# A change to a kernel

A Trainium2 kernel in Tile for eight cores. Each change is traced through the code before it is run; then its result is given, and at the end why.

## The inputs

From the reference program:

~~~python
kernel_name = 'mk_early_fusion_d1_tok_img768_r4_5a510f'
~~~

The reference program's inputs, by name, type and shape, before any split over the cores:

~~~text
x: bfloat16 [32, 3, 96, 96]
txt: bfloat16 [32, 77, 192]
L0_tok_offset_w: bfloat16 [512, 3, 16, 16]
L0_tok_offset_b: bfloat16 [512]
L0_tok_dconv_w: bfloat16 [192, 3, 16, 16]
L0_tok_bn_gamma: bfloat16 [192]
L0_tok_bn_beta: bfloat16 [192]
L0_attn_W_qkv: bfloat16 [192, 576]
L0_attn_b_qkv: bfloat16 [576]
L0_ffn_slots: bfloat16 [64, 192]
L0_ffn_scale: bfloat16 [64]
L0_ffn_fc1_weight: bfloat16 [64, 192, 768]
L0_ffn_fc1_bias: bfloat16 [64, 768]
L0_ffn_fc2_weight: bfloat16 [64, 768, 192]
L0_ffn_fc2_bias: bfloat16 [64, 192]
L0_ffn_norm_weight: bfloat16 [192]
~~~

## The kernel

This version passes the check below.

~~~python
import numpy as np
import ml_dtypes
import concourse.bass as bass
from concourse import mybir
BF = mybir.dt.bfloat16
F32 = mybir.dt.float32
I32 = mybir.dt.int32
ACT = mybir.ActivationFunctionType
ALU = mybir.AluOpType
AX = mybir.AxisListType
ENG = mybir.EngineType
GROUPS = [list(range(8))]
CORES = ("core_a", "core_b", "hbm")
NB = 4
R = 2
XP = 100
TXT = 77
IMG = 36
T = IMG + TXT
D = 192
EPS = 1e-5
LOGEXP = "natural_log_exp_and_others"
GELU = "gelu_and_others"
def input_shard_spec():
    return {
        "x": (CORES, None, None, None),
        "txt": (CORES, None, None),
        "L0_ffn_fc1_weight": (CORES, None, None),
        "L0_ffn_fc1_bias": (CORES, None),
        "L0_ffn_fc2_weight": (CORES, None, None),
        "L0_ffn_fc2_bias": (CORES, None),
    }
C_ID, C_MASK, C_SEL, C_NSEL, C_PERM = 0, 128, 128 + T, 128 + T + 96, 128 + T + 192
C_END = C_PERM + T + 1
def _constants():
    real = np.array([(i % 6) * 6 + i // 6 for i in range(IMG)] + list(range(IMG, T)))
    t, s = real[:, None], real[None, :]
    mask = np.where(s >= t, np.float32(0.99) ** np.maximum(s - t, 0).astype(np.float32), 0.0) / np.sqrt(np.float32(D))
    c = np.zeros((128, C_END), dtype=np.float32)
    c[:, :128] = np.eye(128)
    c[:T, C_MASK:C_MASK + T] = mask
    for b in range(NB):
        for ho in range(6):
            for q in range(4):
                c[b * 32 + ho * 4 + q, C_SEL + q * 24 + ho * 4 + b] = 1.0
    c[:, C_NSEL:C_NSEL + 96] = -c[:, C_SEL:C_SEL + 96]
    c[np.arange(T), C_PERM + real] = 1.0
    return c.astype(ml_dtypes.bfloat16)
def kernel(tc, ins, outs):
    nc = tc.nc
    V, S, P, G = nc.vector, nc.scalar, nc.tensor, nc.gpsimd
    out = outs[0]
    x, txt = ins["x"], ins["txt"]
    consts_d = nc.inline_tensor(_constants(), name="consts")
    with tc.tile_pool(name="sb", bufs=1) as sb, \
            tc.tile_pool(name="wk", bufs=4) as wk, \
            tc.tile_pool(name="ps", bufs=1, space=bass.MemoryType.PSUM) as ps, \
            tc.manual_schedule(engines={ENG.Activation, ENG.DVE, ENG.PE, ENG.SP, ENG.Pool}):
        def bank(n=512, dt=F32, parts=128, name="t"):
            return ps.tile([parts, n], dt, name=name, tag="t", bufs=3)
        def one(tag, n=512, parts=128):
            return ps.tile([parts, n], F32, name=tag, tag=tag)
        S.preload_act_table_set(LOGEXP)
        cst = sb.tile([128, C_END], BF, name="cst")
        nc.scalar.dma_start(out=cst[:, 0:128], in_=consts_d[:, 0:128])
        ow = sb.tile([128, 4, 768], BF, name="ow")
        for i, eng in enumerate((nc.sync, nc.scalar)):
            eng.dma_start(out=ow[:, 2 * i:2 * i + 2, :],
                          in_=ins["L0_tok_offset_w"][i * 256:(i + 1) * 256].rearrange("(q o) c h w -> o q (c h w)", q=2))
        ident = cst[:, 0:128]
        mask = cst[:T, C_MASK:C_MASK + T]
        sel = cst[:, C_SEL:C_SEL + 96]
        nsel = cst[:, C_NSEL:C_NSEL + 96]
        perm = cst[:T, C_PERM:C_PERM + T + 1]
        st = sb.tile([128, 3, 768], BF, name="st")
        V.memset(st[:, 0:2], 0.0)
        G.memset(st[:, 2:3], 0.0)
        for b in range(NB):
            eng = (nc.sync, G)[b % 2]
            p0 = b * 32
            xb = x[b].rearrange("c h w -> c (h w)")
            src = bass.AP(tensor=xb.tensor, offset=xb[0:1, 2 * 96:2 * 96 + 1].offset, ap=[[384, 22], [9216, 3], [1, 768]])
            eng.dma_start(out=st[p0 + 1:p0 + 23], in_=src)
        xe = x.rearrange("b c h w -> b c (h w)")
        nc.sync.dma_start(out=st[0:128:32, :, 192:768], in_=xe[:, :, 0:576])
        G.dma_start(out=st[23:128:32, :, 0:576], in_=xe[:, :, 90 * 96:96 * 96])
        zt = sb.tile([128, 512], BF, name="zt")
        V.memset(zt[:], 0.0)
        owT = sb.tile([97, 8, 512], BF, name="owT")
        nc.sync.dma_start(out=cst[:, 128:], in_=consts_d[:, 128:])
        nc.sync.dma_start(out=owT[96:97, 0, :], in_=ins["L0_tok_offset_b"].rearrange("(a n) -> a n", a=1))
        dw = sb.tile([96, 2, 768], BF, name="dw")
        nc.sync.dma_start(out=dw[:], in_=ins["L0_tok_dconv_w"].rearrange("(h o) c y x -> o h (c y x)", h=2))
        txs = sb.tile([TXT, NB, D], BF, name="txs")
        G.dma_start(out=txs[:], in_=txt.rearrange("b t d -> t b d"))
        slots = sb.tile([64, D], BF, name="slots")
        G.dma_start(out=slots[:], in_=ins["L0_ffn_slots"][:, :])
        sscale = sb.tile([64, 1], BF, name="sscale")
        G.dma_start(out=sscale[:], in_=ins["L0_ffn_scale"].rearrange("(s a) -> s a", a=1))
        wq = sb.tile([97, 2, 576], BF, name="wq")
        nc.sync.dma_start(out=wq[:96], in_=ins["L0_attn_W_qkv"].rearrange("(h p) n -> p h n", h=2))
        nc.sync.dma_start(out=wq[96:97, 0, :], in_=ins["L0_attn_b_qkv"].rearrange("(a n) -> a n", a=1))
        htok = sb.tile([T, NB, D], BF, name="htok")
        nc.sync.dma_start(out=htok[IMG:T], in_=txt.rearrange("b t d -> t b d"))
        gb = sb.tile([96, 2, 2], BF, name="gb")
        nc.sync.dma_start(out=gb[:, 0, :], in_=ins["L0_tok_bn_gamma"].rearrange("(h p) -> p h", h=2))
        nc.sync.dma_start(out=gb[:, 1, :], in_=ins["L0_tok_bn_beta"].rearrange("(h p) -> p h", h=2))
        nw = sb.tile([T, D], BF, name="nw")
        nc.sync.dma_start(out=nw[:], in_=ins["L0_ffn_norm_weight"].rearrange("(a n) -> a n", a=1).to_broadcast([T, D]))
        b2 = sb.tile([8, D], BF, name="b2")
        nc.sync.dma_start(out=b2[:], in_=ins["L0_ffn_fc2_bias"][:, :])
        w1 = sb.tile([97, 8, 2, 768], BF, name="w1")
        w2 = sb.tile([128, 8, 6, D], BF, name="w2")
        nc.sync.dma_start(out=w1[96:97, :, 0, :], in_=ins["L0_ffn_fc1_bias"].rearrange("(a s) n -> a s n", a=1))
        for s in range(8):
            nc.sync.dma_start(out=w1[:96, s], in_=ins["L0_ffn_fc1_weight"][s].rearrange("(h p) o -> p h o", h=2))
        for s in range(8):
            nc.sync.dma_start(out=w2[:, s], in_=ins["L0_ffn_fc2_weight"][s].rearrange("(p j) o -> p j o", j=6))
        epsv = sb.tile([128, 8], F32, name="epsv")
        eps_at = {}
        def const(val):
            if val not in eps_at:
                eps_at[val] = len(eps_at)
                V.memset(epsv[:, eps_at[val]:eps_at[val] + 1], val)
            return eps_at[val]
        SQ = float(np.sqrt(192.0))
        for val in (0.0, -1.0, EPS, EPS * EPS / (1 + EPS), D * EPS, float(np.log(SQ))):
            const(val)
        def rsqrt(dst, src, eps, np_, gain=1.0):
            i, g = const(eps), const(0.0 if gain == 1.0 else float(np.log(gain)))
            S.activation(dst, src, ACT.Ln, bias=epsv[:np_, i:i + 1])
            S.activation(dst, dst, ACT.Exp, scale=-0.5, bias=epsv[:np_, g:g + 1])
        def keep_warm(n, cols=512, tag="sacc0"):
            w = one(tag)
            for _ in range(n):
                P.matmul(w[:, 0:cols], zt[:, 0:128], zt[:, 0:cols], start=True, stop=True, skip_group_check=True)
        ones = sb.tile([T, 128], BF, name="ones")
        V.memset(ones[:], 1.0)
        onef = sb.tile([128, 1], F32, name="onef")
        V.memset(onef[:], 1.0)
        XD = sb.tile([128, 8, 3, XP], BF, name="XD")
        YD = sb.tile([128, 7, 3, XP], BF, name="YD")
        XY = sb.tile([128, 7, 3, XP], BF, name="XY")
        for t_ in (XD, YD):
            f = t_[:].rearrange("p r c w -> p (r c) w")
            V.memset(f[:, :, 0:R], 0.0)
            V.memset(f[:, :, R + 95:XP], 0.0)
        xT = sb.tile([97, 6, 2, 4, 24], BF, name="xT")
        G.memset(xT[96:97, :, 0, 0, :], 1.0)
        ofz = sb.tile([128, 4, 6, 128], BF, name="ofz")
        G.memset(ofz[:], 0.0)
        dwr = sb.tile([96, 2, 768], BF, name="dwr")
        for h in range(2):
            G.tensor_copy(dwr[:, h].rearrange("o (y c x) -> o y c x", c=3, y=16),
                          dw[:, h].rearrange("o (c y x) -> o y c x", c=3, y=16))
        xh = sb.tile([97, 2, NB, T], BF, name="xh")
        G.memset(xh[96:97, 0], 1.0)
        yr = sb.tile([97, 8, 2, 8, NB], BF, name="yr")
        G.memset(yr[96:97, :, 0], 1.0)
        wT = sb.tile([96, 8, D], BF, name="wT")
        qT = sb.tile([96, 2, NB, T], BF, name="qT")
        kT = sb.tile([96, 2, NB, T], BF, name="kT")
        s1 = sb.tile([TXT, 2, NB], F32, name="s1")
        v1 = sb.tile([TXT, NB], F32, name="v1")
        g1 = sb.tile([TXT, NB], F32, name="g1")
        n1 = sb.tile([TXT, NB], F32, name="n1")
        junk = sb.tile([T, D], BF, name="junk")
        xt1 = sb.tile([TXT, NB, D], BF, name="xt1")
        ssq = sb.tile([64, 1], F32, name="ssq")
        sj = sb.tile([64, D], BF, name="sj")
        sl = sb.tile([64, D], BF, name="sl")
        slT = sb.tile([96, 2, 64], BF, name="slT")
        b2a = sb.tile([128, 8], BF, name="b2a")
        b2b = sb.tile([64, 8], BF, name="b2b")
        nws = sb.tile([T, D], BF, name="nws")
        def conv_weights(k4):
            pt = bank(1024, BF)
            for k in range(4):
                for h in range(2):
                    P.transpose(pt[:96, k * 192 + h * 96:k * 192 + h * 96 + 96],
                                dwr[:, h, (k4 * 4 + k) * 96:(k4 * 4 + k + 1) * 96], ident[:96, :96])
            S.copy(wT[:, k4 * 4:k4 * 4 + 4].rearrange("p k o -> p (k o)"), pt[:96, :768])
        def text_stats(b):
            S.activation(junk[:TXT], txs[:, b], ACT.Square, accum_out=s1[:, 1, b:b + 1])
            S.activation(junk[:TXT], txs[:, b], ACT.Copy, accum_out=s1[:, 0, b:b + 1])
        def text_var():
            V.tensor_scalar(n1[:], s1[:, 0], -1.0 / D, None, op0=ALU.mult)
            V.tensor_mul(v1[:], n1[:], n1[:])
            V.scalar_tensor_tensor(v1[:], s1[:, 1], 1.0 / D, v1[:], op0=ALU.mult, op1=ALU.subtract)
            V.tensor_scalar(ssq[:], ssq[:], 1e-10, None, op0=ALU.max)
        def text_rstd():
            rsqrt(g1[:], v1[:], EPS, TXT)
            rsqrt(ssq[:], ssq[:], 0.0, 64)
        def text_bias():
            V.tensor_mul(n1[:], n1[:], g1[:])
            V.tensor_mul(ssq[:], ssq[:], sscale[:])
        def text_norm():
            for b in range(NB):
                S.activation(xt1[:, b], txs[:, b], ACT.Identity, scale=g1[:, b:b + 1], bias=n1[:, b:b + 1])
            S.activation(sl[:], slots[:], ACT.Copy, scale=ssq[:])
            S.mul(nws[:], nw[:], float((1.0 + EPS) ** -0.5))
        def text_transpose():
            pt = bank(1024, BF)
            for h in range(2):
                for b in range(NB):
                    o0 = (h * NB + b) * 78
                    P.transpose(pt[:96, o0:o0 + TXT], xt1[:, b, h * 96:(h + 1) * 96], ident[:TXT, :TXT])
            S.copy(xh[:96, :, :, IMG:T], pt[:96, 0:8 * 78].rearrange("p (h b t) -> p h b t", h=2, b=NB)[:, :, :, 0:TXT])
            pt = bank(1024, BF)
            for h in range(2):
                P.transpose(pt[:96, h * 64:h * 64 + 64], sl[:, h * 96:(h + 1) * 96], ident[:64, :64])
            P.transpose(pt[:, 128:136], b2[:, 0:128], ident[:8, :8])
            P.transpose(pt[:64, 136:144], b2[:, 128:192], ident[:8, :8])
            S.copy(slT[:].rearrange("p h s -> p (h s)"), pt[:96, 0:128])
            S.copy(b2a[:], pt[:, 128:136])
            S.copy(b2b[:], pt[:64, 136:144])
        def text_qk(which):
            dst = (qT, kT)[which]
            for h in range(2):
                pq = bank(NB * TXT, parts=96)
                for c in range(2):
                    kk = 97 - c
                    o0 = which * D + h * 96
                    P.matmul(pq[:], wq[:kk, c, o0:o0 + 96], xh[:kk, c, :, IMG:T], start=c == 0, stop=c == 1)
                S.copy(dst[:, h, :, IMG:T], pq[:].rearrange("p (b t) -> p b t", b=NB))
        keep_warm(5)
        owr = sb.tile([128, 4, 768], BF, name="owr")
        for o in range(4):
            V.tensor_copy(owr[:, o].rearrange("o (y c x) -> o y c x", c=3, y=16),
                          ow[:, o].rearrange("o (c y x) -> o y c x", c=3, y=16))
        owp = []
        for o in range(4):
            owp.append(bank(1024, BF) if o < 3 else ps.tile([128, 1024], BF, name="owp3", tag="off0"))
            for k in range(8):
                P.transpose(owp[o][:96, k * 128:(k + 1) * 128], owr[:, o, k * 96:(k + 1) * 96], ident)
        def offset_weights(o):
            (V.tensor_copy if o % 2 else S.copy)(owT[:96, :, o * 128:(o + 1) * 128],
                                                 owp[o][:96, :].rearrange("p (k o) -> p k o", k=8))
        for o in range(3):
            offset_weights(o)
        def spread(t4):
            return t4[:].rearrange("p w h (y c x) -> p (h y) c w x", y=2, c=3)
        def win(t, r0, c0):
            return t[:, r0:r0 + 4, :, c0:c0 + 96].rearrange("p y c (w x) -> p y c w x", w=6)
        sacc = [one("sacc%d" % i) for i in range(3)]
        def accumulate(pr, first, last, m):
            for wo in range(6):
                for kh in range(2):
                    slot = (wo % 2) * 2 + kh
                    P.matmul(sacc[wo // 2][:96, slot * 96:slot * 96 + 96], pr[:, wo, kh, :], m,
                             start=first and slot == 0, stop=last, skip_group_check=True)
        pr0 = sb.tile([128, 6, 2, 96], BF, name="pr0")
        str_ = st[:].rearrange("p c (r w x) -> p r c w x", r=8, w=6)
        stv = st[:].rearrange("p c (r w) -> p c r w", r=8)
        for k in range(4):
            V.tensor_copy(spread(pr0)[:, k], str_[:, R + k])
        keep_warm(4, tag="off1")
        accumulate(pr0, True, False, sel)
        keep_warm(3, tag="off1")
        offset_weights(3)
        text_stats(0)
        text_stats(1)
        for i in (1, 0, 2):
            (V.tensor_copy if i == 1 else S.copy)(
                xT[:96, 2 * i:2 * i + 2].rearrange("p a b c d -> p (a b c d)"), sacc[i][:96, 0:384])
        V.tensor_sub(YD[:, :, :, R:R + 96].rearrange("p r c w -> p c r w"), stv[:, :, 1:8], stv[:, :, 0:7])
        V.tensor_sub(XD[:, :, :, R:R + 95].rearrange("p r c w -> p c r w"), stv[:, :, :, 1:96], stv[:, :, :, 0:95])
        V.tensor_copy(XD[:, :, :, R - 1:R].rearrange("p r c w -> p c r w"), stv[:, :, :, 0:1])
        V.tensor_scalar(XD[:, :, :, R + 95:R + 96].rearrange("p r c w -> p c r w"), stv[:, :, :, 95:96], -1.0, None, op0=ALU.mult)
        V.tensor_sub(XY[:, :, :, 0:XP - 1], XD[:, 1:8, :, 0:XP - 1], XD[:, 0:7, :, 0:XP - 1])
        offp = [one("off0"), one("off1")]
        d = sb.tile([128, 2, 384], BF, name="d")
        def offsets_out(qo):
            for wo in range(6):
                P.matmul(offp[wo // 4][:, (wo % 4) * 128:(wo % 4 + 1) * 128], ofz[:, qo, wo, :], ident,
                         start=qo == 0 and wo % 4 == 0, stop=qo == 3, skip_group_check=True)
        for qo in range(4):
            pt = bank(144)
            k = 0
            for q in range(4):
                for kh in range(2):
                    kk = 97 if k == 0 else 96
                    P.matmul(pt[:], owT[:kk, k, qo * 128:(qo + 1) * 128], xT[:kk, :, kh, q, :],
                             start=k == 0, stop=k == 7)
                    k += 1
            if qo:
                offsets_out(qo - 1)
            S.copy(ofz[:, qo].rearrange("p w (b h q) -> p w h b q", b=4, h=8)[:, :, 0:6, :, qo],
                   pt[:].rearrange("p (w h b) -> p w h b", w=6, h=6))
        offsets_out(3)
        dv = d[:].rearrange("p y (k w j) -> p y k w j", k=4, w=6)
        for yx in range(2):
            S.copy(dv[:, yx, :, 0:4], offp[0][:, 0:512].rearrange("p (w k j y) -> p y k w j", w=4, k=4, j=16)[:, yx])
            V.tensor_copy(dv[:, yx, :, 4:6], offp[1][:, 0:256].rearrange("p (w k j y) -> p y k w j", w=2, k=4, j=16)[:, yx])
        rp = sb.tile([128, 4, 2, 384], BF, name="rp")
        V.tensor_scalar(rp[:, 0], d[:], 0.0, 1.0, op0=ALU.max, op1=ALU.min)
        V.tensor_scalar(rp[:, 1], d[:], 0.0, -1.0, op0=ALU.min, op1=ALU.max)
        m1 = const(-1.0)
        S.activation(rp[:, 2], d[:], ACT.Relu, bias=epsv[:, m1:m1 + 1])
        S.activation(rp[:, 3], d[:], ACT.Relu, scale=-1.0, bias=epsv[:, m1:m1 + 1])
        far = sb.tile([128, 2], F32, name="far")
        both = sb.tile([128, 2, 384], BF, name="both")
        bjunk = sb.tile([128, 2, 384], BF, name="bjunk")
        bprod = sb.tile([128, 384], BF, name="bprod")
        def far_flags():
            V.tensor_add(both[:], rp[:, 2], rp[:, 3])
            S.activation(bjunk[:], both[:], ACT.Relu, bias=epsv[:, m1:m1 + 1], accum_out=far[:, 1:2])
        def far_both():
            V.tensor_mul(bprod[:], both[:, 0], both[:, 1])
            S.activation(bjunk[:, 0], bprod[:], ACT.Copy, accum_out=far[:, 0:1])
        fs = sb.tile([1, 2], F32, name="fs")
        fi = sb.tile([1, 1], I32, name="fi")
        def far_level():
            pt = bank(2, parts=1)
            P.matmul(pt[:], onef[:], far[:], start=True, stop=True)
            V.tensor_scalar(fs[:], pt[:], 0.0, None, op0=ALU.is_gt)
            V.scalar_tensor_tensor(fi[:], fs[:, 1:2], 2.0, fs[:, 0:1], op0=ALU.mult, op1=ALU.add)
        def text_rest():
            text_stats(2)
            text_stats(3)
            S.activation(sj[:], slots[:], ACT.Square, accum_out=ssq[:])
        gaps = {0: text_rest, 2: lambda: conv_weights(0), 4: lambda: conv_weights(1), 6: far_flags, 7: far_both,
                8: text_var, 9: text_rstd, 12: far_level, 13: lambda: (text_bias(), text_norm())}
        shift = [0, -1, 1, -2]
        wgt = sb.tile([128, 4, 4, 384], BF, name="wgt")
        def cross(i, j):
            return win(XY, R + shift[i], R + shift[j]), wgt[:, i, j, :], (i == 3) != (j == 3)
        def weights(i, j0, j1):
            V.tensor_mul(wgt[:, i, j0:j1], rp[:, j0:j1, 1, :], rp[:, i, 0, :].unsqueeze(1).to_broadcast([128, j1 - j0, 384]))
        def product(eng, term, name):
            img, w, neg = term
            pr = wk.tile([128, 6, 2, 96], BF, name=name, bufs=2 if eng is G else 4)
            wb = w.rearrange("p (k w x) -> p k w x", k=4, w=6).unsqueeze(2).to_broadcast([128, 4, 3, 6, 16])
            eng.tensor_mul(spread(pr), img, wb)
            return pr, nsel if neg else sel
        xs_ = [(win(XD, R, R + shift[j]), rp[:, j, 1, :], j == 3) for j in range(4)]
        ys_ = [(win(YD, R + shift[j], R), rp[:, j, 0, :], j == 3) for j in range(4)]
        on_pool = [ys_[1], ys_[2], ys_[3], cross(1, 2), cross(2, 1)]
        on_vec = [xs_[0], xs_[1], ys_[0], (0, 0, 4), cross(0, 0), cross(0, 1), xs_[2], xs_[3], cross(0, 2), cross(0, 3),
                  (1, 0, 4), (2, 0, 2), cross(1, 0), cross(1, 1), cross(1, 3), (3, 0, 2), cross(2, 0), cross(3, 0), cross(3, 1)]
        tv, tp, n = 0.0, 0.0, 0
        pooled = []
        def feed_pool(count):
            nonlocal tp
            for _ in range(count):
                tp += 2.45
                pooled.append((tp, product(G, on_pool.pop(0), "prp")))
        def drain_pool(now):
            while pooled and pooled[0][0] <= now:
                pr, m = pooled.pop(0)[1]
                accumulate(pr, False, False, m)
        feed_pool(2)
        for item in on_vec:
            if len(item) == 3 and isinstance(item[0], int):
                weights(*item)
                tv += 0.9
                continue
            tv += 0.68
            pr, m = product(V, item, "pr")
            drain_pool(tv)
            accumulate(pr, False, False, m)
            if on_pool and len(pooled) < 2 and (len(on_pool) == 3 or n >= 10):
                feed_pool(1)
            if n in gaps:
                gaps[n]()
            n += 1
        assert not on_pool
        drain_pool(1e9)
        level = nc.values_load(fi[0:1, 0:1], min_val=0, max_val=3)
        with tc.If(level > 0):
            for i in (2, 3):
                weights(i, 2, 4)
            for i in (2, 3):
                for j in (2, 3):
                    pr, m = product(V, cross(i, j), "pr")
                    accumulate(pr, False, i == 3 and j == 3, m)
        sT = sb.tile([96, 6, 2, 4, 24], BF, name="sT")
        for i in range(3):
            (V.tensor_copy if i == 1 else S.copy)(
                sT[:, 2 * i:2 * i + 2].rearrange("p a b c d -> p (a b c d)"), sacc[i][:96, 0:384])
        yp = bank(288, parts=96)
        for h in range(2):
            for k in range(8):
                P.matmul(yp[:, h * 144:(h + 1) * 144], wT[:, k, h * 96:(h + 1) * 96],
                         sT[:, :, k % 2, k // 2, :], start=k == 0, stop=k == 7)
        bst = sb.tile([96, 12], F32, name="bst")
        bsr = sb.tile([96, 8, 12], F32, name="bsr")
        for h in range(2):
            V.bn_stats(bst[:, h * 6:(h + 1) * 6], yp[:, h * 144:(h + 1) * 144])
        text_transpose()
        for which in range(2):
            text_qk(which)
        keep_warm(6, tag="sacc0")
        with tc.collective(replica_groups=GROUPS, shared_outs=[bsr[:]], sems=1) as cc:
            inc = cc.remote_dma_broadcast_einops(bsr[:], bst[:], remote_sem=cc.sems[0], repeat="R p f -> S p R f")
            cc.wait_inc(cc.sems[0], inc, acquire=[bsr[:]])
        mv = sb.tile([96, 2, 2], F32, name="mv")
        for h in range(2):
            V.bn_aggr(mv[:, h], bsr[:, :, h * 6:(h + 1) * 6])
        bsc = sb.tile([96, 2], F32, name="bsc")
        bbi = sb.tile([96, 2], F32, name="bbi")
        rsqrt(bsc[:], mv[:, :, 1], EPS, 96)
        S.preload_act_table_set(GELU)
        V.tensor_mul(bsc[:], bsc[:], gb[:, 0, :])
        V.tensor_mul(bbi[:], mv[:, :, 0], bsc[:])
        V.tensor_sub(bbi[:], gb[:, 1, :], bbi[:])
        hT = sb.tile([96, 2, NB, IMG], BF, name="hT")
        for h in range(2):
            S.activation(hT[:, h].rearrange("p b i -> p i b"), yp[:, h * 144:(h + 1) * 144].rearrange("p (i b) -> p i b", b=NB),
                         ACT.Gelu, bias=bbi[:, h:h + 1], scale=bsc[:, h:h + 1])
        S.preload_act_table_set(LOGEXP)
        NI = NB * IMG
        sm = bank(NI, parts=96)
        for h in range(2):
            P.matmul(sm[:], ones[:96, :96], hT[:, h], start=h == 0, stop=h == 1)
        keep_warm(3, tag="sacc1")
        xc = sb.tile([96, 2, NI], BF, name="xc")
        sq = sb.tile([96, 2, NI], BF, name="sq")
        for h in range(2):
            V.scalar_tensor_tensor(xc[:, h], sm[:], -1.0 / D, hT[:, h].rearrange("p b t -> p (b t)"), op0=ALU.mult, op1=ALU.add)
        V.tensor_mul(sq[:], xc[:], xc[:])
        vr = bank(NI, parts=96)
        for h in range(2):
            P.matmul(vr[:], ones[:96, :96], sq[:, h], start=h == 0, stop=h == 1)
        pt = bank(1024, BF)
        for b in range(NB):
            for h in range(2):
                P.transpose(pt[:IMG, b * D + h * 96:b * D + h * 96 + 96], hT[:, h, b, :], ident[:96, :96])
        keep_warm(2, tag="sacc1")
        rs = sb.tile([96, NI], F32, name="rs")
        rsqrt(rs[:], vr[:], D * EPS, 96, SQ)
        S.copy(htok[0:IMG].rearrange("p b d -> p (b d)"), pt[:IMG, 0:NB * D])
        for h in range(2):
            V.tensor_mul(xh[:96, h, :, 0:IMG], xc[:, h].rearrange("p (b t) -> p b t", b=NB),
                         rs[:].rearrange("p (b t) -> p b t", b=NB))
        for which, dst in ((0, qT), (1, kT)):
            pq = bank(2 * NI, parts=96)
            for h in range(2):
                for c in range(2):
                    kk = 97 - c
                    o0 = which * D + h * 96
                    P.matmul(pq[:, h * NI:(h + 1) * NI], wq[:kk, c, o0:o0 + 96], xh[:kk, c, :, 0:IMG], start=c == 0, stop=c == 1)
            (S.copy if which else V.tensor_copy)(dst[:, :, :, 0:IMG], pq[:].rearrange("p (h b t) -> p h b t", h=2, b=NB))
        pairs = ((0, 1), (2, 3))
        v = sb.tile([T, NB, D], BF, name="v")
        pp = sb.tile([T, NB, T], BF, name="pp")
        for pr2, bs in enumerate(pairs):
            pv = one("sacc%d" % (1 + pr2), 384, T)
            for i, b in enumerate(bs):
                for c in range(2):
                    kk = 97 - c
                    P.matmul(pv[:, i * D:(i + 1) * D], xh[:kk, c, b, :], wq[:kk, c, 384:576], start=c == 0, stop=c == 1)
            scp = bank(2 * T, parts=T)
            for i, b in enumerate(bs):
                for c in range(2):
                    P.matmul(scp[:, i * T:(i + 1) * T], kT[:, c, b, :], qT[:, c, b, :], start=c == 0, stop=c == 1)
            S.copy(v[:, bs[0]:bs[0] + 2].rearrange("p b d -> p (b d)"), pv[:])
            V.tensor_mul(pp[:, bs[0]:bs[0] + 2], scp[:].rearrange("p (b s) -> p b s", b=2),
                         mask.unsqueeze(1).to_broadcast([T, 2, T]))
        h2p = [one("off0", parts=T), one("off1", parts=T)]
        for pr2, bs in enumerate(pairs):
            for i, b in enumerate(bs):
                o = h2p[pr2][:, i * D:(i + 1) * D]
                P.matmul(o, ident[:T, :T], htok[:, b, :], start=True, stop=False)
                P.matmul(o, pp[:, b, :], v[:, b, :], start=False, stop=True)
        keep_warm(8, tag="sacc1")
        h2 = sb.tile([T, NB, D], BF, name="h2")
        st2 = sb.tile([T, NB, 6], F32, name="st2")
        mv2 = sb.tile([T, NB, 2], F32, name="mv2")
        g2 = sb.tile([T, NB], F32, name="g2")
        xn = sb.tile([T, NB, D], BF, name="xn")
        tok = sb.tile([T, NB, D], BF, name="tok")
        nrm = sb.tile([T, NB], F32, name="nrm")
        tokT = sb.tile([96, 2, NB, T], BF, name="tokT")
        def hp(b):
            return h2p[b // 2][:, (b % 2) * D:(b % 2 + 1) * D]
        for bs in pairs:
            for b in bs:
                V.bn_stats(st2[:, b], hp(b))
                V.bn_aggr(mv2[:, b], st2[:, b])
            rsqrt(g2[:, bs[0]:bs[0] + 2], mv2[:, bs[0]:bs[0] + 2, 1], EPS * EPS / (1 + EPS), T)
        for bs in pairs:
            for b in bs:
                V.tensor_scalar(xn[:, b], hp(b), mv2[:, b, 0:1], g2[:, b:b + 1], op0=ALU.subtract, op1=ALU.mult)
                V.tensor_mul(xn[:, b], xn[:, b], nws[:])
                S.activation(junk[:], xn[:, b], ACT.Square, accum_out=nrm[:, b:b + 1])
        lst = [bank(2 * T, parts=64) for _ in range(2)]
        lts = [one("sacc0", 256, T), one("sacc2", 256, T)]
        dm = sb.tile([64, NB], F32, name="dm")
        dg = sb.tile([64, NB, 64], BF, name="dg")
        for pr2, bs in enumerate(pairs):
            bb = slice(bs[0], bs[0] + 2)
            V.tensor_scalar(nrm[:, bb], nrm[:, bb], 1e-10, None, op0=ALU.max)
            rsqrt(nrm[:, bb], nrm[:, bb], 0.0, T)
            pt = bank(1024, BF)
            for i, b in enumerate(bs):
                V.tensor_scalar(tok[:, b], xn[:, b], nrm[:, b:b + 1], None, op0=ALU.mult)
                for h in range(2):
                    o0 = (h * 2 + i) * 114
                    P.transpose(pt[:96, o0:o0 + T], tok[:, b, h * 96:(h + 1) * 96], ident[:T, :T])
            S.copy(tokT[:, :, bb, :], pt[:96, 0:4 * 114].rearrange("p (h b t) -> p h b t", h=2, b=2)[:, :, :, 0:T])
            for c in range(2):
                P.matmul(lst[pr2][:], slT[:, c, :], tokT[:, c, bb, :], start=c == 0, stop=c == 1)
            for b in bs:
                for c in range(2):
                    P.matmul(lts[0][:, b * 64:(b + 1) * 64], tokT[:, c, b, :], slT[:, c, :], start=b == 0 and c == 0, stop=False,
                             skip_group_check=True)
            V.tensor_reduce(dm[:, bb], lst[pr2][:].rearrange("p (b t) -> p b t", b=2), axis=AX.X, op=ALU.max, negate=True)
            V.tensor_mul(dg[:, bb], ident[:64, :64].unsqueeze(1).to_broadcast([64, 2, 64]),
                         dm[:, bb].unsqueeze(2).to_broadcast([64, 2, 64]))
            for b in bs:
                P.matmul(lts[0][:, b * 64:(b + 1) * 64], ones[:64, :T], dg[:, b, :], start=False, stop=b == NB - 1,
                         skip_group_check=True)
            for b in bs:
                for c in range(2):
                    P.matmul(lts[1][:, b * 64:(b + 1) * 64], tokT[:, c, b, :], slT[:, c, :], start=c == 0, stop=c == 1)
        de = sb.tile([T, NB, 64], BF, name="de")
        S.activation(de[:].rearrange("p b s -> p (b s)"), lts[0][:], ACT.Exp)
        dsp = bank(256, parts=96)
        P.matmul(dsp[:], ones[:T, :96], de[:].rearrange("p b s -> p (b s)"), start=True, stop=True)
        yps = bank(512, parts=96)
        for h in range(2):
            for b in range(NB):
                o0 = (h * NB + b) * 64
                P.matmul(yps[:, o0:o0 + 64], xn[:, b, h * 96:(h + 1) * 96], de[:, b, :], start=True, stop=True)
        dsr = sb.tile([96, 256], F32, name="dsr")
        S.activation(dsr[:], dsp[:], ACT.Ln)
        S.activation(dsr[:], dsr[:], ACT.Exp, scale=-1.0)
        ys = sb.tile([96, 8, 2, 8, NB], BF, name="ys")
        for h in range(2):
            V.tensor_mul(ys[:, :, h].rearrange("p S s b -> p b S s"),
                         yps[:, h * 256:(h + 1) * 256].rearrange("p (b S s) -> p b S s", b=NB, S=8),
                         dsr[:].rearrange("p (b S s) -> p b S s", b=NB, S=8))
        with tc.collective(replica_groups=GROUPS, shared_outs=[yr[:]], sems=1) as cc:
            inc = cc.remote_dma_broadcast_einops(
                yr[:96].rearrange("p R h s b -> p R (h s b)"), ys[:].rearrange("p S h s b -> p S (h s b)"),
                remote_sem=cc.sems[0], rearrange="R p S f -> S p R f")
            cc.wait_inc(cc.sems[0], inc, acquire=[yr[:]])
        cm = sb.tile([T, NB], F32, name="cm")
        V.tensor_reduce(cm[:], lts[1][:].rearrange("p (b s) -> p b s", b=NB), axis=AX.X, op=ALU.max, negate=True)
        ce = sb.tile([T, NB, 64], BF, name="ce")
        cs = sb.tile([T, NB], F32, name="cs")
        cn = sb.tile([T, NB, 64], BF, name="cn")
        for b in range(NB):
            S.activation(ce[:, b], lts[1][:, b * 64:(b + 1) * 64], ACT.Exp, bias=cm[:, b:b + 1], accum_out=cs[:, b:b + 1])
        S.preload_act_table_set(GELU)
        V.reciprocal(cs[:], cs[:])
        V.tensor_mul(cn[:], ce[:], cs[:].unsqueeze(2).to_broadcast([T, NB, 64]))
        T1 = T + 1
        cT = sb.tile([64, NB, T1], BF, name="cT")
        pt = bank(512, parts=64)
        for b in range(NB):
            P.matmul(pt[:, b * T1:(b + 1) * T1], cn[:, b], perm, start=True, stop=True)
        V.tensor_copy(cT[:].rearrange("p b t -> p (b t)"), pt[:, 0:NB * T1])
        for i in range(2):
            V.tensor_copy(h2[:, 2 * i:2 * i + 2].rearrange("p b d -> p (b d)"), h2p[i][:, 0:384])
        keep_warm(4, tag="sacc1")
        hg = sb.tile([128, 8, 6, 32], BF, name="hg")
        for sp in range(4):
            f1 = one(("sacc0", "sacc1", "sacc2", "off0")[sp])
            for si in range(2):
                s = 2 * sp + si
                for j in range(6):
                    o0 = si * 192 + j * 32
                    for c in range(2):
                        kk = 97 - c
                        P.matmul(f1[:, o0:o0 + 32], w1[:kk, s, c].rearrange("p (m j) -> p j m", j=6)[:, j, :],
                                 yr[:kk, :, c, s, :], start=c == 0, stop=c == 1)
            S.activation(hg[:, 2 * sp:2 * sp + 2].rearrange("p s j b -> p (s j b)"), f1[:, 0:384], ACT.Gelu)
        cuts = ((0, 128), (128, 64))
        y2s = [sb.tile([n, 8, 8, NB], BF, name="y2s%d" % i) for i, (_, n) in enumerate(cuts)]
        y2r = [sb.tile([n, 8, 8, NB], BF, name="y2r%d" % i) for i, (_, n) in enumerate(cuts)]
        y2c = sb.tile([64, NB, D], BF, name="y2c")
        with tc.collective(replica_groups=GROUPS, shared_outs=[y2r[0][:], y2r[1][:]], sems=2) as cc:
            for i, (d0, n) in enumerate(cuts):
                y2p = bank(256, parts=n)
                for s in range(8):
                    for j in range(6):
                        P.matmul(y2p[:, s * 32:(s + 1) * 32], w2[:, s, j, d0:d0 + n], hg[:, s, j, :],
                                 start=j == 0, stop=j == 5)
                V.tensor_add(y2s[i][:].rearrange("p S s b -> p s S b"),
                             y2p[:].rearrange("p (s S b) -> p s S b", s=8, S=8),
                             (b2a, b2b)[i][:].unsqueeze(2).unsqueeze(3).to_broadcast([n, 8, 8, NB]))
                inc = cc.remote_dma_broadcast_einops(
                    y2r[i][:].rearrange("p R s b -> p R (s b)"), y2s[i][:].rearrange("p S s b -> p S (s b)"),
                    remote_sem=cc.sems[i], rearrange="R p S f -> S p R f")
            U = T1 // 2
            fos = [one(t_, parts=U) for t_ in ("sacc0", "sacc1", "sacc2", "off0")]
            for b in range(NB):
                for k in range(2):
                    P.matmul(fos[b][:, k * D:(k + 1) * D], perm[:, k:T1:2], h2[:, b, :], start=k == 0, stop=False,
                             skip_group_check=True)
            for i in range(2):
                cc.wait_inc(cc.sems[i], inc, acquire=[y2r[i][:]])
        for i, (d0, n) in enumerate(cuts):
            pt = bank(512, BF, parts=64)
            for b in range(NB):
                P.transpose(pt[:, b * n:(b + 1) * n], y2r[i][:, :, :, b].rearrange("p R s -> p (R s)"), ident[:n, :n])
            (S.copy if i else V.tensor_copy)(y2c[:, :, d0:d0 + n], pt[:, 0:NB * n].rearrange("p (b d) -> p b d", b=NB))
        ot = sb.tile([U, NB, 2, D], BF, name="ot")
        og = sb.tile([U, 2, 8, 2, 2 * D], BF, name="og")
        ov = out.rearrange("(r b) t d -> b t r d", r=8)
        with tc.collective(replica_groups=GROUPS, shared_outs=[og[:]], sems=2) as cc:
            for b in range(NB):
                fo = fos[b]
                for k in range(2):
                    P.matmul(fo[:, k * D:(k + 1) * D], cT[:, b, k:T1:2], y2c[:, b], start=False, stop=k == 1,
                             skip_group_check=True)
                (V.tensor_copy if b % 2 else S.copy)(ot[:, b].rearrange("p k d -> p (k d)"), fo[:, 0:2 * D])
                if b % 2:
                    inc = cc.remote_dma_broadcast_einops(og[:, b // 2].rearrange("p r b f -> p r (b f)"),
                                                         ot[:, b - 1:b + 1].rearrange("p b k d -> p (b k d)"),
                                                         remote_sem=cc.sems[b // 2], repeat="R p f -> S p R f")
            for i in range(2):
                cc.wait_inc(cc.sems[i], inc, acquire=[og[:, i]])
        for b in range(NB):
            src = bass.AP(tensor=out[:, :, :].tensor, offset=b * T * D,
                          ap=[[2 * D, U - 1], [NB * T * D, 8], [1, 2 * D]])
            (nc.sync, nc.scalar)[b % 2].dma_start(out=src, in_=og[0:U - 1, b // 2, :, b % 2, :])
        for i in range(2):
            (nc.sync, nc.scalar)[i].dma_start(
                out=out.rearrange("(r b) t d -> t r b d", r=8)[T - 1:T, :, 2 * i:2 * i + 2, :],
                in_=og[U - 1:U, i, :, :, 0:D])
~~~

## The check

Each version is built for the chip and then run in the instruction-level simulator with its race detector on. The run must end, and the outputs must be finite and agree with the reference within bounds. A version can fail by a data race, a semaphore race, a deadlock, NaN or inf, wrong values, a read of memory that it has not written, or a refusal by the build. The simulator fills memory that was never written with NaN and refuses most reads of bytes that still belong to an earlier tile. Tile gives a tile its slot at its first write; tiles of one tag take their slots in the order in which the code first writes them, while other ready work may be reordered; a deadlock over slots is found when the kernel is built. The race detector takes semaphore waits and drains, with what follows from them, as order. Queue order serves between TensorE's matmuls and transposes, except in the row-tile case below; on another engine it does not order a compute instruction's write after an earlier compute instruction's read, whatever the distance. It also counts as data races, when nothing orders them, two engines on one PSUM bank and 32-partition quadrant, reads included; two matmuls from different row tiles of one tiling mode into one bank and quadrant; and two Pool instructions in which different Q7 cores both read or both write the same 16 partitions, the cores being counted from each operand's start partition. A wait on an engine's compute instruction covers its earlier compute instructions. Most reads of SBUF or PSUM bytes last written under another tensor's name are refused, padding included.

## Change 1, to the kernel above

~~~diff
--- before.py
+++ after.py
@@ -258,11 +258,10 @@
         accumulate(pr0, True, False, sel)
         keep_warm(3, tag="off1")
         offset_weights(3)
-        text_stats(0)
-        text_stats(1)
         for i in (1, 0, 2):
             (V.tensor_copy if i == 1 else S.copy)(
                 xT[:96, 2 * i:2 * i + 2].rearrange("p a b c d -> p (a b c d)"), sacc[i][:96, 0:384])
+        text_stats(0)
         V.tensor_sub(YD[:, :, :, R:R + 96].rearrange("p r c w -> p c r w"), stv[:, :, 1:8], stv[:, :, 0:7])
         V.tensor_sub(XD[:, :, :, R:R + 95].rearrange("p r c w -> p c r w"), stv[:, :, :, 1:96], stv[:, :, :, 0:95])
         V.tensor_copy(XD[:, :, :, R - 1:R].rearrange("p r c w -> p c r w"), stv[:, :, :, 0:1])
@@ -310,17 +309,19 @@
             S.activation(bjunk[:, 0], bprod[:], ACT.Copy, accum_out=far[:, 0:1])
         fs = sb.tile([1, 2], F32, name="fs")
         fi = sb.tile([1, 1], I32, name="fi")
+        def far_sum():
+            farp.append(bank(2, parts=1))
+            P.matmul(farp[0][:], onef[:], far[:], start=True, stop=True)
         def far_level():
-            pt = bank(2, parts=1)
-            P.matmul(pt[:], onef[:], far[:], start=True, stop=True)
-            V.tensor_scalar(fs[:], pt[:], 0.0, None, op0=ALU.is_gt)
+            V.tensor_scalar(fs[:], farp[0][:], 0.0, None, op0=ALU.is_gt)
             V.scalar_tensor_tensor(fi[:], fs[:, 1:2], 2.0, fs[:, 0:1], op0=ALU.mult, op1=ALU.add)
+        farp = []
         def text_rest():
-            text_stats(2)
-            text_stats(3)
+            for b in (1, 2, 3):
+                text_stats(b)
             S.activation(sj[:], slots[:], ACT.Square, accum_out=ssq[:])
         gaps = {0: text_rest, 2: lambda: conv_weights(0), 4: lambda: conv_weights(1), 6: far_flags, 7: far_both,
-                8: text_var, 9: text_rstd, 12: far_level, 13: lambda: (text_bias(), text_norm())}
+                8: text_var, 9: text_rstd, 10: far_sum, 13: far_level, 12: lambda: (text_bias(), text_norm())}
         shift = [0, -1, 1, -2]
         wgt = sb.tile([128, 4, 4, 384], BF, name="wgt")
         def cross(i, j):
@@ -335,16 +336,17 @@
             return pr, nsel if neg else sel
         xs_ = [(win(XD, R, R + shift[j]), rp[:, j, 1, :], j == 3) for j in range(4)]
         ys_ = [(win(YD, R + shift[j], R), rp[:, j, 0, :], j == 3) for j in range(4)]
-        on_pool = [ys_[1], ys_[2], ys_[3], cross(1, 2), cross(2, 1)]
-        on_vec = [xs_[0], xs_[1], ys_[0], (0, 0, 4), cross(0, 0), cross(0, 1), xs_[2], xs_[3], cross(0, 2), cross(0, 3),
-                  (1, 0, 4), (2, 0, 2), cross(1, 0), cross(1, 1), cross(1, 3), (3, 0, 2), cross(2, 0), cross(3, 0), cross(3, 1)]
+        on_pool = [(None, ys_[1]), (None, ys_[2]), (None, ys_[3]), (1, cross(1, 2)), (2, cross(2, 1))]
+        have = {None}
+        on_vec = [xs_[0], xs_[1], ys_[0], (0, 0, 4), cross(0, 0), cross(0, 1), (1, 0, 4), xs_[2], xs_[3], cross(0, 2), cross(0, 3),
+                  (2, 0, 2), cross(1, 0), cross(1, 1), cross(1, 3), (3, 0, 2), cross(2, 0), cross(3, 0), cross(3, 1)]
         tv, tp, n = 0.0, 0.0, 0
         pooled = []
         def feed_pool(count):
             nonlocal tp
             for _ in range(count):
                 tp += 2.45
-                pooled.append((tp, product(G, on_pool.pop(0), "prp")))
+                pooled.append((tp, product(G, on_pool.pop(0)[1], "prp")))
         def drain_pool(now):
             while pooled and pooled[0][0] <= now:
                 pr, m = pooled.pop(0)[1]
@@ -353,13 +355,14 @@
         for item in on_vec:
             if len(item) == 3 and isinstance(item[0], int):
                 weights(*item)
+                have.add(item[0])
                 tv += 0.9
                 continue
             tv += 0.68
             pr, m = product(V, item, "pr")
             drain_pool(tv)
             accumulate(pr, False, False, m)
-            if on_pool and len(pooled) < 2 and (len(on_pool) == 3 or n >= 10):
+            if on_pool and len(pooled) < 2 and on_pool[0][0] in have:
                 feed_pool(1)
             if n in gaps:
                 gaps[n]()
~~~

### Trace

1. The diff in order.
 - Stats hunk: `text_stats(0)` and `text_stats(1)` leave the place after `offset_weights(3)`; `text_stats(0)` now follows the three `xT` copies. Touches `junk`, `txs`, `s1` column 0, ACT only.
 - `far_level` is split: `far_sum` allocates `bank(2, parts=1)` (tag "t", bufs=3) into the list `farp` and runs the matmul; `far_level` keeps the two Vector instructions.
 - `text_rest` now runs `text_stats` for b = 1, 2, 3 and then the slots square.
 - `gaps`: 10 is `far_sum`, 13 is `far_level`, 12 is text bias and norm.
 - `on_pool` entries become pairs (needed row, term); `have` records which weight rows were issued; `(1, 0, 4)` moves ahead of `xs_[2]` in `on_vec`.
 - `feed_pool` pops `[1]`; the feed condition becomes `on_pool[0][0] in have`.

2. Statistics. Does each `s1` column still have a writer before its first read? `text_stats(b)` writes `s1[:, 1, b]` and `s1[:, 0, b]`. Column 0 is written before the `YD` line, and columns 1, 2, 3 at n = 0. The first reader is `text_var` at n = 8, `V.tensor_scalar(n1[:], s1[:, 0], ...)`. `ssq` is written at the end of `text_rest` and first read in the same `text_var`. All four columns and `ssq` are therefore written first, and the ACT-to-Vector edge is a tracked tile dependency. `junk` is rewritten by ACT alone there, and Tile tracks that write after write as well. Nobody between the old and new places reads `s1`.

3. The `xT` copies on ACT now come earlier than two Square/Copy pairs, `text_stats(0)` and `text_stats(1)`. They read `sacc[0]` and `sacc[2]` after `accumulate(pr0, True, False, sel)`. Their semaphore need is the same accumulate on PE, so moving the statistics removes no producer.

4. Names. `far_sum` and `far_level` both use `farp`, bound by `farp = []` below their definitions. Could a call precede the binding? The first call is from `gaps` inside the `on_vec` loop, after the binding. `farp[0]` exists from n = 10 and is read at n = 13. The dict has 10, 12 and 13 once each, so the out-of-order literal changes nothing.

5. The Pool schedule by hand, since the new condition could leave terms behind or pick a term whose weights are missing. `feed_pool(2)`: ys1 due at 2.45, ys2 at 4.90.
 - n=0 xs0 tv 0.68; n=1 xs1 1.36; n=2 ys0 2.04. `len(pooled)` is 2, no feed.
 - Weights row 0: tv 2.94, `have` = {None, 0}.
 - n=3 cross(0,0), 3.62: ys1 drains, one pooled, head needs None, so ys3 is fed, due 7.35.
 - n=4 cross(0,1), 4.30: two pooled. Weights row 1: 5.20, `have` gains 1.
 - n=5 xs2, 5.88: ys2 drains; head needs 1, so cross(1,2) is fed, due 9.80.
 - n=6 xs3 6.56, n=7 cross(0,2) 7.24: two pooled.
 - n=8 cross(0,3), 7.92: ys3 drains; one pooled, head needs 2, absent, no feed. Weights row 2: 8.82.
 - n=9 cross(1,0), 9.50: one pooled, cross(2,1) is fed, due 12.25. `on_pool` is now empty.
 - n=10 cross(1,1), 10.18: cross(1,2) drains. n=11 cross(1,3), 10.86. Weights row 3: 11.76.
 - n=12 cross(2,0), 12.44: cross(2,1) drains. n=13 cross(3,0), n=14 cross(3,1).
 All five Pool terms and all fifteen Vector terms are accumulated once; `assert not on_pool` holds.

6. Are the weights written before Pool reads them? cross(1,2) reads `wgt[:, 1, 2]`; `weights(1, 0, 4)` wrote columns 0 to 3 on Vector before the feed at n = 5. cross(2,1) reads `wgt[:, 2, 1]`; `weights(2, 0, 2)` wrote columns 0 and 1 before n = 9. The Vector products read after too: cross(1,0), (1,1), (1,3) after row 1, and cross(2,0) and cross(3,0), (3,1) after rows 2 and 3 over columns 0:2. The `If` writes columns 2:4 of rows 2 and 3, untouched by the diff. `weights(1, 0, 4)` itself reads `rp` rows 0 to 3, finished by Vector and ACT lines before the loop. Each Pool read of a Vector write is a recorded dependency.

7. Slots of `prp`, bufs=2. Could Pool wait on a slot whose release is queued behind itself? ys3 is the third tile: its slot comes from ys1, whose accumulate was issued on PE in the drain just before. cross(1,2) takes the slot of ys2, drained at n = 5 before the feed. cross(2,1) takes the slot of ys3, drained at n = 8. Every release precedes its taker in the code, and PE's wait for a Pool product always names an earlier Pool instruction. No cycle forms. `pr` with bufs=4 has an accumulate in each trip, before the next product, so it closes alike.

8. Tag "t" with a bank held across trips. `far_sum` takes one of three banks at n = 10, released by the `is_gt` line at n = 13. Gaps 11 and 12 allocate no bank: `text_bias` and `text_norm` use SBUF only. conv_weights took its two at n = 2 and n = 4, released by `S.copy`. The next taker is `yp`, after the loop. First-write order of the tag is unchanged, so no starvation arises.

9. The flag matmul. `far[:, 1:2]` is written at n = 6 and `far[:, 0:1]` at n = 7, both by ACT `accum_out`; `far_sum` at n = 10 reads both. `onef` is memset early. The output is `[1, 2]` in its own bank, with `start=True`. The Trainium skill's PSUM page says a first matmul clears written-bits over its whole 2 KiB bank on the quadrants it writes, so a shared bank would hurt the open `sacc` groups. Here `sacc0` to `sacc2` are separate tags and two live PSUM tiles never share a bank. The interleaving is harmless. After that matmul, up to n = 13, PE writes only `sacc` banks, so Vector's later read of `farp[0]`, which Tile makes wait for the matmul, meets no other engine there.

10. Text order. At n = 12 `text_bias` multiplies `n1` by `g1` and `ssq` by `sscale`, with `text_rstd` done at n = 9; `text_norm` follows with `xt1`, `sl` and `nws`, read much later in `text_transpose`. `text_norm` shares no buffer with `far_level`. `fi` is written at n = 13, before `nc.values_load`.

11. Values. The `sacc` sums take the same twenty terms with the same signs (`nsel` where `neg`), in a different fp32 order; `start` stays on `pr0` alone. That is a rounding change only.

12. Weighing. The riskiest new access is Pool's earlier read of `wgt[:, 1, 2]` at n = 5; `have.add(item[0])` after `weights(*item)` with the test `on_pool[0][0] in have` places it behind its writer. The held flag bank is second, closed by the absence of takers between n = 10 and 13. No fault was met in the printed lines, so a pass is forecast.

Verdict before the run: it passes the check (chance of passing: 95 in 100).

### Result

The version passed the check.

## Why change 1 passed

A near version read memory that it had not written, or went out of bounds:

~~~text
concourse.bass_interp.WorkerFailure: Worker process crashed during simulation: 1 (exit code 1), 2 (exit code 1), 3 (exit code 1), 4 (exit code 1), 5 (exit code 1), 6 (exit code 1), 7 (exit code 1), 8 (exit code 1)
Worker 1 raised RuntimeError: Attempt to read data for sbuf tensor wgt_381 (id: 59) accessed memory that's uninitialized
(The other workers' errors are in this exception's `raised`, and on stderr.)
~~~

From that version to this one:

~~~diff
--- before.py
+++ after.py
@@ -337,5 +337,6 @@
         xs_ = [(win(XD, R, R + shift[j]), rp[:, j, 1, :], j == 3) for j in range(4)]
         ys_ = [(win(YD, R + shift[j], R), rp[:, j, 0, :], j == 3) for j in range(4)]
-        on_pool = [ys_[1], ys_[2], ys_[3], cross(1, 2), cross(2, 1)]
+        on_pool = [(None, ys_[1]), (None, ys_[2]), (None, ys_[3]), (1, cross(1, 2)), (2, cross(2, 1))]
+        have = {None}
         on_vec = [xs_[0], xs_[1], ys_[0], (0, 0, 4), cross(0, 0), cross(0, 1), (1, 0, 4), xs_[2], xs_[3], cross(0, 2), cross(0, 3),
                   (2, 0, 2), cross(1, 0), cross(1, 1), cross(1, 3), (3, 0, 2), cross(2, 0), cross(3, 0), cross(3, 1)]
@@ -346,5 +347,5 @@
             for _ in range(count):
                 tp += 2.45
-                pooled.append((tp, product(G, on_pool.pop(0), "prp")))
+                pooled.append((tp, product(G, on_pool.pop(0)[1], "prp")))
         def drain_pool(now):
             while pooled and pooled[0][0] <= now:
@@ -355,4 +356,5 @@
             if len(item) == 3 and isinstance(item[0], int):
                 weights(*item)
+                have.add(item[0])
                 tv += 0.9
                 continue
@@ -361,5 +363,5 @@
             drain_pool(tv)
             accumulate(pr, False, False, m)
-            if on_pool and len(pooled) < 2 and (len(on_pool) == 3 or n >= 5):
+            if on_pool and len(pooled) < 2 and on_pool[0][0] in have:
                 feed_pool(1)
             if n in gaps:
~~~

The easiest break is a Pool product reading a row of `wgt` before Vector writes it. `feed_pool` traces the next `on_pool` term at once, so the code order of the feed and `weights` decides it. In the passing kernel `n >= 10` held back both cross terms: `(1, 0, 4)` and `(2, 0, 2)` came before n = 9.

The near version used `n >= 5`. `cross(1, 2)` is fed at n = 5, tv 5.88, after row 1 is written, and is safe. At n = 8, tv 7.92, `ys_[3]` (due 7.35) drains, one term stays pooled, and `n >= 5` lets `cross(2, 1)` be fed. `weights(2, 0, 2)` comes only after that trip, so `wgt[:, 2, 1]` holds nothing yet. The message names `wgt_381` as uninitialized; it does not name the reader, but that product is the only read of `wgt` traced before the `weights` call that writes its columns.

In this version the head is `(2, cross(2, 1))`. At n = 8 `have` is {None, 0, 1}, so `on_pool[0][0] in have` refuses. After `weights(*item)` and `have.add(item[0])`, the feed happens at n = 9, tv 9.50. The rule comes from the code's order and the message: a tile read must follow its write as traced, since a dependency is recorded only on a write already made.

On a chip. No chip run of this version is shown, and a pass in the simulator leaves that open.

The trace in hindsight. The forecast was right. Step 5 decided it, with step 6: the hand schedule stops the feed at n = 8 with "head needs 2, absent, no feed" and makes it at n = 9, after row 2. Recounted, the due times 2.45, 4.90, 7.35, 9.80, 12.25 and the tv values to 12.44 agree. One detail of step 10 is false: `nws` is not read in `text_transpose` but later, in `V.tensor_mul(xn[:, b], xn[:, b], nws[:])`; that is still after its write, so the forecast does not change. The result settles the doubts over the flag bank held from n = 10 to 13 and over the two `prp` slots. No step rested on left-out lines.

To carry over. When products are fed to another engine earlier in a generated schedule, run the feed condition trip by trip and check that each operand's writing call is traced before the feed; a trip count such as `n >= 5` does not guarantee that, while the test on the written row does here, because the columns that `cross(1, 2)` and `cross(2, 1)` read lie within those that `(1, 0, 4)` and `(2, 0, 2)` write.
